# A change to a kernel

A Trainium2 kernel in raw Bass. Each change is traced through the code before it is run; then its result is given, and at the end why.

## The inputs

From the reference program:

~~~python
kernel_name = 'mk_metaformer_d1_conv_nchw768_r4_93a065'
~~~

The reference program's inputs, by name, type and shape:

~~~text
x: float32 [8, 192, 16, 16]
L0_conv_Wq: float32 [192, 192]
L0_conv_Wk: float32 [192, 192]
L0_conv_Wv: float32 [192, 192]
L0_conv_Wb: float32 [192, 12]
L0_conv_Wo: float32 [192, 192]
L0_ffn_gate_w: float32 [8, 192]
L0_ffn_gate_b: float32 [8]
L0_ffn_w_fc: float32 [8, 768, 192]
L0_ffn_b_fc: float32 [8, 768]
L0_ffn_w_proj: float32 [8, 192, 768]
L0_ffn_b_proj: float32 [8, 192]
~~~

## The kernel

This version passes the check below. Parts that the changes do not touch are left out, as marked.

~~~python
from contextlib import ExitStack
import concourse.bass as bass
from concourse import mybir
B, C, L = 8, 192, 256
TP = 128
NT = B * L // TP
H, D, CH = 12, 16, 16
NC = L // CH
HC = C // 2
KVW = 2 * H * D
QBW = H * D + H
E, HID = 8, 768
# ... lines 13 to 31 left out
INVERSE = {4: (0, 4), 5: (4, 7), 6: (7, 10), 7: (10, 15)}
LATER = {0: (0, 3), 1: (3, 6), 2: (6, 8), 3: (8, 10), 4: (10, 15)}
LH = H // HS
ONE = 1
WSCALE = 64.0
GSCALE = 1024.0
SPILL = 2 * TP
STATISTICS = 7
def program(nc, x, consts, wqkvb, wo, gate, wfc, bias, wproj, out):
    f32, f16 = mybir.dt.float32, mybir.dt.float16
    ALU, ACT, AX = mybir.AluOpType, mybir.ActivationFunctionType, mybir.AxisListType
    ds = bass.ds
    ctx = ExitStack()
    with ctx:
        def sb(name, shape, dt=f32):
            return ctx.enter_context(nc.sbuf_tensor(name, shape, dt))
        semaphores = []
        early = ctx.enter_context(ExitStack())
        held_by = [ctx]
        def sem(name):
            semaphores.append(held_by[0].enter_context(nc.semaphore(name)))
            return semaphores[-1]
        s_cst = sem("s_cst")
        def sem2(name):
            return [sem(f"{name}{u}") for u in range(2)]
        def dram(name, shape, dt=f32):
            return nc.dram_tensor(name, shape, dt, kind="Internal").ap()
        d_kv = dram("d_kv", (NT, TP, KVW))
        d_n = dram("d_n", (NT, TP, C))
        d_pt = dram("d_pt", (NT, TP, 2 * C))
        d_q = dram("d_q", (NT, TP, C))
        d_x = dram("d_x", (TP, NT, 2 * C), f16)
        d_b = dram("d_b", (2, E * (HID + C)), f16)
        cst = sb("cst", [128, CW])
        ident = cst[:, ID0:ID0 + 128]
        x_sb = sb("x_sb", [128, NT, C])
        r_sb = sb("r_sb", [128, NT, C])
        st_sb = sb("st_sb", [128, NT, 6])
        mean = sb("mean", [128, NT])
        rstd = sb("rstd", [128, NT])
# ... lines 72 to 77 stand in the diff
        wol = sb("wol", [HC, 2, C], f16)
        ps = ctx.enter_context(nc.psum_tensor("ps", [128, 8, 512], f32))
        w_up = [sb(f"w_up{k}", [128, E, HID], f16) for k in range(5)]
        pjh = sb("pjh", [128, E, HB * C], f16)
        pjl = sb("pjl", [128, E, HB * C], f16)
        u32 = mybir.dt.uint32
        CK, CI, GH = 0, 1, 2
        take = sb("take", [128, ST], u32)
        give = sb("give", [128, ST], u32)
        bpw = sb("bpw", [2, E, C], f16)
        ones = sb("ones", [128, TP], f16)
        ident16 = sb("ident16", [128, TP], f16)
        xb = [sb(f"xb{u}", [66, WIDE], f16) for u in range(2)]
        gates = sb("gates", [128, 2, NT])
        owner = sb("owner", [128, 1], mybir.dt.int32)
        count16 = sb("count16", [128, TP], f16)
        row16 = sb("row16", [128, NT], f16)
        gth = sb("gth", [HC + 1, 2, E], f16)
        gtl = sb("gtl", [HC + 1, 2, E], f16)
        gts = sb("gts", [HC + 1, 2, E])
        bq = sb("bq", [64, E * (HID + C) // 64])
        bqh = sb("bqh", [64, E * (HID + C) // 64], f16)
        bql = sb("bql", [64, E * (HID + C) // 64], f16)
        tri = sb("tri", [128, TP], f16)
        bridge = ctx.enter_context(ExitStack())
        def sbb(name, shape, dt=f32):
            return bridge.enter_context(nc.sbuf_tensor(name, shape, dt))
        DEEP = 2
        last_n = sbb("last_n", [128, CH, LH, CH])
        last_m = sbb("last_m", [128, CH, LH, CH])
        prod = sbb("prod", [128, LH * CH * CH // 4])
        spare = w_up[4][:, E - 3:E, :].rearrange("p e n -> p (e n)").bitcast(f32)
        nw = [spare[:, u * C:(u + 1) * C].rearrange("p (a r i) -> p a r i", a=3, r=4) for u in range(2)]
        ptw = [spare[:, 2 * (u + 1) * C:2 * (u + 2) * C].rearrange("p (a r i) -> p a r i", a=3, r=4) for u in range(2)]
        mtc = [sbb(f"mtc{v}", [128, H, CH]) for v in range(DEEP)]
        kvt = [sbb(f"kvt{v}", [128, H, 2 * D]) for v in range(DEEP)]
        qt = [sbb(f"qt{v}", [128, H, D]) for v in range(DEEP)]
        pt = [sbb(f"pt{v}", [128, H, 2 * CH]) for v in range(DEEP)]
# ... lines 116 to 141 left out
        def eliminate(eng, math, lane_n, lane_m, m, done, first):
            rows, w = CH - 1 - m, m + 1
            pr = prod[:, 0:rows * LH * w].rearrange("p (i h j) -> p i h j", i=rows, h=LH)
            below = lane_m[:, 0:w, :, m + 1:CH].rearrange("p j h i -> p i h j")
            if first + 2 * m:
                eng.wait_ge(done, first + 2 * m)
            math.tensor_tensor(
                pr, lane_n[:, m + 1:CH, :, m].unsqueeze(3).broadcast_to([128, rows, LH, w]),
                lane_m[:, 0:w, :, m].rearrange("p j h -> p h j").unsqueeze(1).broadcast_to([128, rows, LH, w]),
                ALU.mult).then_inc(done, 1)
            eng.wait_ge(done, first + 2 * m + 1)
            math.tensor_tensor(below, below, pr, ALU.subtract).then_inc(done, 1)
        held_by[0] = early
        PARTS = ((0, 4), (4, NT))
        s_x, s_w, s_wo = sem2("s_x"), sem("s_w"), sem("s_wo")
        s_bn = sem("s_bn")
        s_dv = sem("s_dv")
        s_eps = sem("s_eps")
        started = [0]
        def start_at_one(eng, end=None):
            end = len(semaphores) if end is None else end
            for s in semaphores[started[0]:end]:
                eng.sem_inc(s, ONE)
            started[0] = end
        def by_constant(eng, *values):
            for value in values:
                if not isinstance(value, int):
                    eng.compute_val(ONE + value)
            eng.wait_ge(s_cst, 16)
        def norm_statistics(chain, eps, lo, hi):
            me, mo = st_sb[:, lo:hi, 1], st_sb[:, lo:hi, 4]
            mn, ta, tb = mean[:, lo:hi], tmpa[:, lo:hi], tmpb[:, lo:hi]
            chain(nc.vector.tensor_tensor(mn, me, mo, ALU.add))
            chain(nc.vector.tensor_scalar(mn, mn, 0.5, None, ALU.mult))
            chain(nc.vector.tensor_tensor(ta, me, mn, ALU.subtract))
            chain(nc.vector.tensor_tensor(ta, ta, ta, ALU.mult))
# ... lines 178 to 183 stand in the diff
            tw = [sbm(f"tw{u}", [128, 2, C]) for u in range(2)]
            tTh = [sbm(f"tTh{u}", [HC, 2, 2, TP], f16) for u in range(2)]
            tTl = [sbm(f"tTl{u}", [HC, 2, 2, TP], f16) for u in range(2)]
            wqkvb_sb = sbm("wqkvb_sb", [HC, 2, KVW + QBW])
            wqh = sbm("wqh", [HC, 2, KVW + QBW], f16)
            wql = sbm("wql", [HC, 2, KVW + QBW], f16)
            kvw = [sbm(f"kvw{u}", [128, 2, H, 2 * D]) for u in range(3)]
            qw = [sbm(f"qw{u}", [128, 2, H, D]) for u in range(3)]
            qn = [sbm(f"qn{u}", [128, 2, H, 2 * D]) for u in range(2)]
            sqw = [sbm(f"sqw{u}", [128, 2, 2 * H, D]) for u in range(2)]
            ssw = [sbm(f"ssw{u}", [128, 2, 2 * H]) for u in range(2)]
            rnw = [sbm(f"rnw{u}", [128, 2, 2 * H]) for u in range(2)]
            kqT = [sbm(f"kqT{u}", [128, 3, 2, TP]) for u in range(2)]
            part = [w_up[3][:, j, :].bitcast(f32).rearrange("p (s a r i) -> p s a r i", s=2, a=3, r=4) for j in range(2)]
            early_s = sbm("early_s", [1, 1])
            lane_n, lane_m = lanes_in
            t_ready, t_added, tT_filled, tT_high, tT_out = (sem("t_ready"), sem("t_added"), sem("tT_filled"),
                                                            sem("tT_high"), sem("tT_out"))
            wq_high, wq_low = sem("wq_high"), sem("wq_low")
            kv_done, qb_done, kv_out, qb_out = sem("kv_done"), sem("qb_done"), sem("kv_out"), sem("qb_out")
            sq_done, sm_done, ss_done, rn_done, kn_done, q_in = (sem("sq_done"), sem("sm_done"), sem("ss_done"),
                                                                 sem("rn_done"), sem("kn_done"), sem("q_in"))
            s_rs = sem("s_rs")
            kT_filled, qT_filled, kT_out, qT_out = (sem("kT_filled"), sem("qT_filled"), sem("kT_out"),
                                                    sem("qT_out"))
            g_done, p_ready, part_out, nb_in, n_ready = (sem2("g_done"), sem("p_ready"), sem("part_out"), sem("nb_in"),
                                                         sem2("n_ready"))
            st_n, st_pt = sem2("st_n"), sem2("st_pt")
            st_kv, st_q = ([sem(f"{name}{u}") for u in range(3)] for name in ("st_kv", "st_q"))
            pads = sem("pads")
            s_inv = sem("s_inv")
            ln_ld = sem("ln_ld")
            scores = ps[:, 4:8, 0:3 * 64].rearrange("p r (a s i) -> p a r s i", a=3, s=2)
            with nc.Block() as block:
                @block.sync
                def _(sp):
                    for part, (lo, hi) in enumerate(PARTS):
                        sp.dma_start(x_sb[:, lo:hi, :], x.rearrange("p (t c) -> p t c", t=NT)[:, lo:hi, :])\
                            .then_inc(s_x[part], 16)
                        if part == 0:
# ... lines 224 to 226 left out
                    def store_kvq(b):
                        sp.wait_ge(kn_done, b + 1)
# ... lines 229 to 240 left out
                                         nw[j][:, :, :, :].rearrange("p a r i -> p (a r i)")).then_inc(st_n[j] if b + 1 < B else end_n, 16)
                            sp.wait_ge(p_ready, 2 * b + j + 1)
                            sp.dma_start(d_pt[2 * b + j, :, :],
                                         ptw[j][:, :, :, :].rearrange("p a r i -> p (a r i)")).then_inc(st_pt[j] if b + 1 < B else end_p, 16)
                        if b == 3:
                            for j in range(2):
                                sp.wait_ge(st_n[j], 16 * (b + 1))
                            load_lanes(sp, lane_n, 0, ln_ld)
                        if b == 5:
                            for c in range(DEEP):
                                load_kv(sp, c)
                                load_q(sp, c)
                                load_p(sp, c)
                    sp.wait_ge(s_inv, 2 * (CH - 1))
                    for c in range(DEEP):
                        load_inverse(sp, c)
                    sp.wait_ge(s_wo, 16)
                    for u in range(3):
                        sp.wait_ge(st_kv[u], 16 * len(range(u, B, 3)))
                        sp.wait_ge(st_q[u], 16 * len(range(u, B, 3)))
                    for u in range(2):
                        sp.wait_ge(st_pt[u], 16 * (B - 1))
                        sp.wait_ge(st_n[u], 16 * (B - 1))
                @block.gpsimd
                def _(pool):
                    nc.gpsimd.memset(eps_c[:, :], -0.5).then_inc(s_eps, 1)
                    for u in range(2):
                        nc.gpsimd.memset(qn[u][:, :, :, :], 0.0).then_inc(pads, 1)
                    def unit_lanes(q):
                        lanes = (lane_m, last_m)[q]
                        nc.gpsimd.memset(lanes[:, :, :, :], 0.0).then_inc(pads, 1)
                        pool.wait_ge(pads, 2 + (CH + 1) * q + 1)
                        for j in range(CH):
                            nc.gpsimd.memset(lanes[:, j, :, j], 1.0).then_inc(pads, 1)
                    def residual(b):
# ... lines 276 to 295 stand in the diff
                    def inverse(b):
                        lo, hi = INVERSE[b]
                        if lo == 0:
                            pool.wait_ge(pads, 2 + CH + 1)
# ... lines 300 to 318 stand in the diff
                            dense_q(b + 1)
                        if b in INVERSE:
                            inverse(b)
                @block.scalar
                def _(act):
                    act.wait_ge(s_eps, 1)
                    nc.scalar.activation(early_s[:, :], eps_c[0:1, 0:1], ACT.Silu)
                    act.wait_ge(s_w, 16)
                    nc.scalar.activation(wqh[:, :, :], wqkvb_sb[:, :, :], ACT.Copy, scale=WSCALE)
                    nc.scalar.activation(wqkvb_sb[:, :, :], wqkvb_sb[:, :, :], ACT.Copy, scale=WSCALE).then_inc(wq_high, 1)
                    def out_tT(b):
                        act.wait_ge(tT_filled, b + 1)
                        if b >= 2:
                            act.wait_ge(qb_done, 2 * b - 2)
                        nc.scalar.activation(tTh[b % 2][:, :, :, :].rearrange("p a b n -> p (a b n)"),
                                             ps[0:HC, 0, :], ACT.Copy).then_inc(tT_high, 1)
                    def out_kvq(b, j):
                        u = b % 3
                        act.wait_ge(kv_done, 2 * b + j + 1)
                        if j == 0 and b >= 3:
                            act.wait_ge(st_kv[u], 16 * (b // 3))
                            act.wait_ge(st_q[u], 16 * (b // 3))
                            act.wait_ge(kT_filled, 2 * b - 4)
                        nc.scalar.activation(kvw[u][:, j, :, :].rearrange("p h d -> p (h d)"),
                                             ps[:, 2, 0:KVW], ACT.Silu, scale=1.0 / WSCALE).then_inc(kv_out, 1)
                        act.wait_ge(qb_done, 2 * b + j + 1)
                        nc.scalar.activation(qw[u][:, j, :, :].rearrange("p h d -> p (h d)"),
                                             ps[:, 3, 0:C], ACT.Silu, scale=1.0 / WSCALE)
                        nc.scalar.activation(beta[:, 2 * b + j, :], ps[:, 3, C:QBW], ACT.Tanh, scale=0.5 / WSCALE)\
                            .then_inc(qb_out, 1)
                    def squares(b):
                        act.wait_ge(kv_out, 2 * b + 2)
                        act.wait_ge(qb_out, 2 * b + 2)
                        if b >= 2:
                            act.wait_ge(sm_done, b - 1)
                        nc.scalar.activation(sqw[b % 2][:, :, 0:H, :], kvw[b % 3][:, :, :, 0:D], ACT.Square)
                        nc.scalar.activation(sqw[b % 2][:, :, H:2 * H, :], qw[b % 3][:, :, :, :], ACT.Square)\
# ... lines 356 to 365 left out
                    def out_scores(b, j):
# ... lines 367 to 369 left out
                        for a in range(2):
                            last = nc.scalar.activation(part[j][:, a, :, :, :], scores[:, :, :, 0, a * CH:(a + 1) * CH],
                                                        ACT.Copy, scale=cst[:, MP0 + a:MP0 + a + 1])
                        last.then_inc(part_out, 1)
                    out_tT(0)
                    out_tT(1)
                    for b in range(2):
                        for j in range(2):
                            out_kvq(b, j)
                        squares(b)
                    out_tT(2)
                    act.wait_ge(s_cst, 16)
                    for b in range(B):
                        out_kqT(b, 0)
                        if b + 2 < B:
                            out_kvq(b + 2, 0)
                        out_kqT(b, 1)
                        out_scores(b, 0)
                        if b + 3 < B:
                            out_tT(b + 3)
                        if b + 2 < B:
                            out_kvq(b + 2, 1)
                            squares(b + 2)
                        out_scores(b, 1)
                @block.vector
                def _(dve):
                    count = [0]
                    def chain(ins):
                        count[0] += 1
                        ins.then_inc(s_dv, 1)
                        dve.wait_ge(s_dv, count[0])
                    def moments(part):
                        lo, hi = PARTS[part]
                        dve.wait_ge(s_x[part], 16)
                        for t in range(lo, hi):
                            last = nc.vector.bn_stats(st_sb[:, t, :], x_sb[:, t, :])
                        last.then_inc(s_bn, 1)
# ... lines 407 to 412 stand in the diff
                            dve.wait_ge(tT_filled, b - 1)
                            dve.wait_ge(t_added, b - 1)
                        for t in range(2 * b, 2 * b + 2):
                            last = nc.vector.tensor_scalar(tw[b % 2][:, t % 2, :], x_sb[:, t, :],
                                                           mean[:, t:t + 1], rstd[:, t:t + 1], ALU.subtract, ALU.mult)
                        last.then_inc(t_ready, 1)
                    def low_t(b):
                        u = b % 2
                        dve.wait_ge(tT_high, b + 1)
                        if b >= 2:
                            dve.wait_ge(qb_done, 2 * b - 2)
                        nc.vector.tensor_tensor(tTl[u][:, :, :, :].rearrange("p a b n -> p (a b n)"), ps[0:HC, 0, :],
                                                tTh[u][:, :, :, :].rearrange("p a b n -> p (a b n)"), ALU.subtract)\
                            .then_inc(tT_out, 1)
                    def sums(b):
                        u = b % 2
                        dve.wait_ge(sq_done, b + 1)
                        nc.vector.tensor_reduce(ssw[u][:, :, :], sqw[u][:, :, :, :], AX.X, ALU.add).then_inc(sm_done, 1)
                        nc.vector.tensor_scalar(beta[:, 2 * b:2 * b + 2, :], beta[:, 2 * b:2 * b + 2, :], 0.5, 0.5,
# ... lines 432 to 437 stand in the diff
                        nc.vector.tensor_tensor(kvw[b % 3][:, :, :, 0:D], kvw[b % 3][:, :, :, 0:D],
                                                rnw[u][:, :, 0:H].unsqueeze(3).broadcast_to([128, 2, H, D]), ALU.mult)
                        if b >= 2:
                            dve.wait_ge(qT_filled, 2 * b - 2)
                            dve.wait_ge(q_in, b - 1)
                        nc.vector.tensor_tensor(qn[u][:, :, :, 0:D], qw[b % 3][:, :, :, :],
                                                rnw[u][:, :, H:2 * H].unsqueeze(3).broadcast_to([128, 2, H, D]), ALU.mult)\
                            .then_inc(kn_done, 1)
                    def masked_q(b, j):
                        dve.wait_ge(g_done[j], b + 1)
                        if b:
                            dve.wait_ge(st_pt[j], 16 * b)
                        nc.vector.tensor_tensor(
                            ptw[j][:, :, :, :], scores[:, :, :, 1, :],
                            cst[:, MU0:MU0 + 32].unsqueeze(1).unsqueeze(1).broadcast_to([128, 3, 4, 32]), ALU.mult)\
                            .then_inc(p_ready, 1)
                    def scaled_k(b, j):
                        i = 2 * b + j
                        dve.wait_ge(part_out, i + 1)
                        if b:
                            dve.wait_ge(st_n[j], 16 * b)
                        nc.vector.tensor_tensor(nw[j][:, :, :, :], part[j][:, 0, :, :, :], part[j][:, 1, :, :, :], ALU.add)\
                            .then_inc(nb_in, 1)
                        dve.wait_ge(nb_in, i + 1)
                        dve.wait_ge(ss_done, b + 1)
                        nc.vector.tensor_tensor(
                            nw[j][:, :, :, :].rearrange("p a r i -> p (a r) i"),
                            nw[j][:, :, :, :].rearrange("p a r i -> p (a r) i"),
                            beta[:, i, :].unsqueeze(2).broadcast_to([128, H, CH]), ALU.mult).then_inc(n_ready[j], 1)
                    moments(0)
                    dve.wait_ge(wq_high, 1)
                    nc.vector.tensor_tensor(wql[:, :, :], wqkvb_sb[:, :, :], wqh[:, :, :], ALU.subtract).then_inc(wq_low, 1)
                    deviation(0)
                    tokens(0)
# ... lines 472 to 476 left out
                    deviation(1)
# ... lines 478 to 501 left out
                def _(pe):
# ... lines 503 to 533 left out
                    def turn_kq(b, j):
                        i = 2 * b + j
                        if j == 0:
                            pe.wait_ge(kn_done, b + 1)
# ... lines 538 to 604 left out
        with ExitStack() as scan:
            def sbs(name, shape, dt=f32):
                return scan.enter_context(nc.sbuf_tensor(name, shape, dt))
            def of(name):
                return ctx.enter_context(nc.semaphore(name))
            mb = [sbs(f"mb{u}", [128, H, 2, CH]) for u in range(2)]
# ... lines 611 to 615 left out
            ub = [sbs(f"ub{u}", [128, H, D]) for u in range(2)]
# ... lines 617 to 626 left out
            mv2, sq2 = of("mv2"), of("sq2")
# ... lines 628 to 647 left out
            with nc.Block() as block:
# ... lines 649 to 680 left out
                def _(pool):
# ... lines 682 to 685 left out
                                src.rearrange("p (g h) d -> p g h d", g=HG), cst[:, MP0 + a:MP0 + a + 1], None, ALU.mult)
                        last.then_inc(done, 1)
                    nc.gpsimd.memset(zero[:, :], 0.0).then_inc(zu, 1)
                    for c in range(NC):
                        u, v = c % 2, c % DEEP
                        pool.wait_ge(ld_kv[v], 16 * (c // DEEP + 1))
                        if c >= 2:
                            pool.wait_ge(ku_done, c - 1)
                        spread(kx[u], kvt[v][:, :, 0:D], kx_done)
                        if c == 0:
                            expert_in(pool, 0)
                            pool.wait_ge(wo_h, 1)
                            nc.gpsimd.tensor_tensor(wol[:, :, :], wo_sb[:, :, :], woh[:, :, :], ALU.subtract)\
                                .then_inc(wo_l, 1)
                            pool.wait_ge(last_ld, 16 * HS)
                        elif c % 2 == 1 and c >= 5:
                            expert_in(pool, (c - 1) // 2)
                        for m in range(*LATER.get(c, (0, 0))):
                            eliminate(pool, nc.gpsimd, last_n, last_m, m, last_inv, 0)
                    done = [0]
                    def chain(ins):
                        done[0] += 1
                        ins.then_inc(g_prep, 1)
                        pool.wait_ge(g_prep, done[0])
                    pool.wait_ge(s_gt, 32)
                    chain(nc.gpsimd.tensor_copy(gth[:, :, :], gts[:, :, :]))
                    chain(nc.gpsimd.tensor_tensor(gtl[:, :, :], gts[:, :, :], gth[:, :, :], ALU.subtract))
                    chain(nc.gpsimd.memset(ones[:, :], 1.0))
                    chain(nc.gpsimd.tensor_copy(tri[:, :], cst[:, TR0:TR0 + TP]))
                    chain(nc.gpsimd.tensor_copy(count16[:, :], cst[:, IO0:IO0 + TP]))
                    chain(nc.gpsimd.tensor_copy(row16[:, :], cst[:, DI0:DI0 + NT]))
                    chain(nc.gpsimd.tensor_scalar(bq[:, :], bq[:, :], WSCALE / 8, 8.0, ALU.mult, ALU.mult))
                    chain(nc.gpsimd.tensor_copy(bqh[:, :], bq[:, :]))
                    chain(nc.gpsimd.tensor_tensor(bql[:, :], bq[:, :], bqh[:, :], ALU.subtract))
# ... lines 720 to 728 stand in the diff
                        u, v = c % 2, c % DEEP
                        dve.wait_ge(ld_m[v], 16 * HS * (c // DEEP + 1))
                        nc.vector.tensor_tensor(mtc[v][:, :, :], mtc[v][:, :, :],
                                                beta[:, c, :].unsqueeze(2).broadcast_to([128, H, CH]), ALU.mult)\
                            .then_inc(m_beta, 1)
                        dve.wait_ge(m_beta, c + 1)
                        if c >= 2:
                            dve.wait_ge(wy_done, c - 1)
                        nc.vector.tensor_tensor(
                            mb[u][:, :, :, :], mtc[v][:, :, :].unsqueeze(2).broadcast_to([128, H, 2, CH]),
                            cst[:, MP0:MP0 + 2].unsqueeze(1).unsqueeze(3).broadcast_to([128, H, 2, CH]), ALU.mult)\
                            .then_inc(mb_done, 1)
                    def expert_low(i):
                        e, w = i // 2, i // 2 % 2
                        if i == 0:
                            dve.wait_ge(end_n, 32)
                            dve.wait_ge(end_p, 32)
                        if i % 2 == 0:
                            dve.wait_ge(fs_hi, 4 * e + 2)
                            nc.vector.scalar_tensor_tensor(w_up[3][:, e, :], fcs[w][:, 0:HID], WSCALE, w_up[0][:, e, :],
                                                           ALU.mult, ALU.subtract).then_inc(fs_lo, 1)
                        else:
                            dve.wait_ge(fs_hi, 4 * e + 4)
                            nc.vector.scalar_tensor_tensor(w_up[4][0:64, e, :], fcs[w][0:64, HID:2 * HID], WSCALE,
                                                           w_up[1][0:64, e, :], ALU.mult, ALU.subtract).then_inc(fs_lo, 1)
                            nc.vector.scalar_tensor_tensor(pjl[:, e, :], pjs[w][:, :], WSCALE, pjh[:, e, :],
                                                           ALU.mult, ALU.subtract).then_inc(fs_lo, 1)
                    def o_low(c):
                        dve.wait_ge(oh_done, c + 1)
                        if c >= 2:
                            dve.wait_ge(y_done, c - 1)
                        nc.vector.tensor_tensor(oTl[c % 2][:, :, :].rearrange("p a n -> p (a n)"), ps[0:HC, 7, 0:2 * TP],
                                                oTh[c % 2][:, :, :].rearrange("p a n -> p (a n)"), ALU.subtract)\
                            .then_inc(ol_done, 1)
                    def y_in(c):
                        dve.wait_ge(y_done, c + 1)
                        nc.vector.scalar_tensor_tensor(r_sb[:, c, :], ps[:, 7, 2 * TP:2 * TP + C], 1.0 / WSCALE, r_sb[:, c, :],
                                                       ALU.mult, ALU.add).then_inc(y_out, 1)
# ... lines 767 to 769 left out
                    spread_m(0)
                    spread_m(1)
                    for c in range(NC):
                        u = c % 2
                        dve.wait_ge(ub_done, c + 1)
                        dve.wait_ge(ws_done, c + 1)
                        if c >= 2:
                            dve.wait_ge(o_done, c - 1)
                        nc.vector.tensor_tensor(uo[u][:, :], ub[u][:, :, :].rearrange("p h d -> p (h d)"), ps[:, 5, 0:C],
                                                ALU.subtract).then_inc(u_done, 1)
                        if c:
                            o_low(c - 1)
                        if c + 2 < NC:
                            spread_m(c + 2)
                        if c + 1 < NC:
                            dve.wait_ge(ku_done, c + 1)
                            if c:
                                dve.wait_ge(o_done, c)
                            nc.vector.tensor_tensor(
                                s_sb[1 - u][:, :, :, :], state.rearrange("p b (g n) -> p b g n", n=GW),
                                cst[:, HM0:HM0 + GW].unsqueeze(1).unsqueeze(1).broadcast_to([128, 4, HG, GW]), ALU.mult)\
                                .then_inc(s_ready, 1)
                        if c >= 2:
                            expert_low(c - 2)
                        if c:
                            y_in(c - 1)
                    o_low(NC - 1)
                    expert_low(NC - 2)
                    expert_low(NC - 1)
                    y_in(NC - 1)
                    dve.wait_ge(fs_lo, 3 * E)
                    dve.wait_ge(bn_done, NC)
                    count = [0]
                    def chain(ins):
                        count[0] += 1
# ... lines 805 to 810 stand in the diff
                    def w_in(c):
                        u = c % 2
                        both = ps[:, 4, 0:KVW].rearrange("p (g h s d) -> p s g h d", g=HG, s=2, d=D)
                        act.wait_ge(wy_done, c + 1)
                        if c >= 2:
                            act.wait_ge(w_t, c - 1)
                        for a in range(2):
                            last = nc.scalar.activation(wx[u][:, :, a, :].rearrange("p g (h d) -> p g h d", d=D),
                                                        both[:, 0, :, :, :], ACT.Copy, scale=cst[:, MP0 + a:MP0 + a + 1])
                        last.then_inc(wx_done, 1)
                        if c >= 2:
                            act.wait_ge(u_done, c - 1)
                        nc.scalar.activation(ub[u][:, :, :].rearrange("p (g h) d -> p g h d", g=HG), both[:, 1, :, :, :],
                                             ACT.Copy).then_inc(ub_done, 1)
                    def spread_q(c):
                        u, v = c % 2, c % DEEP
                        act.wait_ge(ld_q[v], 16 * (c // DEEP + 1))
                        if c >= 2:
                            act.wait_ge(q_t, c - 1)
                        for a in range(2):
                            last = nc.scalar.activation(qx[u][:, :, a, :].rearrange("p g (h d) -> p g h d", d=D),
                                                        qt[v][:, :, :].rearrange("p (g h) d -> p g h d", g=HG), ACT.Copy,
                                                        scale=cst[:, MP0 + a:MP0 + a + 1])
                        last.then_inc(qx_done, 1)
                    def w_turned(c):
                        act.wait_ge(w_t, c + 1)
                        if c >= 2:
                            act.wait_ge(ws_done, c - 1)
                        nc.scalar.activation(wT[c % 2][:, :, :].rearrange("p g n -> p (g n)"), ps[:, 6, 0:HG * TP], ACT.Copy)\
                            .then_inc(w_out, 1)
                    def q_turned(c):
                        act.wait_ge(q_t, c + 1)
                        if c >= 2:
                            act.wait_ge(o_done, c - 1)
# ... lines 845 to 895 left out
                def _(pe):
# ... lines 897 to 903 left out
                    def w_and_u(c, u, n):
# ... lines 905 to 910 left out
                        for h in range(H):
# ... lines 912 to 953 left out
                    def output(c, u, n):
# ... lines 955 to 965 left out
                        for h in range(H):
# ... lines 967 to 1032 left out
        def sbr(name, shape, dt=f32):
            return route.enter_context(nc.sbuf_tensor(name, shape, dt))
# ... lines 1035 to 1056 left out
        before = sbr("before", [128, 2, E, E])
# ... lines 1058 to 1069 left out
        with nc.Block() as block:
            @block.sync
            def _(sp):
                for k, part in enumerate((bqh, bql)):
                    sp.dma_start(d_b[k:k + 1, 0:E * HID].rearrange("a (q n) -> (a q) n", q=64), part[:, 0:E * HID // 64])\
                        .then_inc(s_bp, 16)
                    sp.dma_start(d_b[k:k + 1, E * HID:E * (HID + C)].rearrange("a (q n) -> (a q) n", q=64),
                                 part[:, E * HID // 64:E * (HID + C) // 64]).then_inc(s_bp, 16)
# ... lines 1078 to 1092 left out
            def _(dve):
                def normed(r):
                    for u in range(4):
# ... lines 1096 to 1098 left out
                        nc.vector.tensor_scalar(xw[u][:, :],
                                                r_sb[:, ds(t, 1), :].rearrange("p t c -> p (t c)"),
                                                mean[:, ds(t, 1)], rstd[:, ds(t, 1)], ALU.subtract, ALU.mult)\
# ... lines 1102 to 1122 left out
                def chain(ins):
                    count[0] += 1
                    ins.then_inc(s_rt, 1)
                    dve.wait_ge(s_rt, ONE + count[0])
                def wide(ap):
                    return ap.unsqueeze(2).broadcast_to([128, NT, E])
                first = cst[:, TB0:TB0 + E].unsqueeze(1).broadcast_to([128, NT, E])
                for k in range(2):
# ... lines 1131 to 1135 left out
                    if k == 0:
                        chain(nc.vector.scalar_tensor_tensor(sc[:, :, :], sel[0], -1e30, sc[:, :, :],
                                                             ALU.mult, ALU.add))
                nc.vector.tensor_tensor(taken[:, :, :], sel[0], sel[1], ALU.add).then_inc(tk_done, 1)
# ... lines 1140 to 1142 left out
                chain(nc.vector.tensor_tensor(more[:, :, :], load[:, :].unsqueeze(2).broadcast_to([128, E, NX]),
                                              cst[:, TS0:TS0 + NX].unsqueeze(1).broadcast_to([128, E, NX]), ALU.is_gt))
                nc.vector.tensor_reduce(items[:, 0, :], more[:, :, :].rearrange("p e (j s) -> p e j s", s=2)[:, :, :, 1],
                                        AX.X, ALU.add)
                chain(nc.vector.tensor_reduce(blocks[:, :], more[:, :, :], AX.X, ALU.add))
                nc.vector.tensor_reduce(total[:, 0:1], items[:, 0, :], AX.X, ALU.add)
                chain(nc.vector.scalar_tensor_tensor(items[:, 1, :], items[:, 0, :], -2.0, blocks[:, :], ALU.mult, ALU.add))
                nc.vector.tensor_scalar(total[:, 1:2], total[:, 0:1], -1.0, float(PAIRS), ALU.mult, ALU.add)
                nc.vector.tensor_scalar(total[:, 2:3], total[:, 0:1], 2.0, None, ALU.mult)
                chain(nc.vector.tensor_tensor(before[:, :, :, :], items[:, :, :].unsqueeze(2).broadcast_to([128, 2, E, E]),
                                              cst[:, EB0:EB0 + E * E].rearrange("p (a b) -> p a b", a=E).unsqueeze(1)
                                              .broadcast_to([128, 2, E, E]), ALU.mult))
                nc.vector.tensor_scalar(limit[:, :], items[:, 0, :], float(WIDE), None, ALU.mult)
                chain(nc.vector.tensor_reduce(ahead[:, :, :], before[:, :, :, :], AX.X, ALU.add))
                nc.vector.tensor_scalar(lone[:, :], ahead[:, 1, :], total[:, 1:2], 0.0, ALU.min, ALU.max)
                nc.vector.tensor_scalar(base[:, :], ahead[:, 0, :], float(WIDE), None, ALU.mult)
                chain(nc.vector.tensor_tensor(beyond[:, :, :], ps[:, 4, 0:NT * E].rearrange("p (t e) -> p t e", e=E),
                                              limit[:, :].unsqueeze(1).broadcast_to([128, NT, E]), ALU.is_ge))
                nc.vector.scalar_tensor_tensor(lone[:, :], ahead[:, 1, :], total[:, 2:3], lone[:, :], ALU.add, ALU.add)
                nc.vector.tensor_tensor(ends[:, :], base[:, :], limit[:, :], ALU.add)
                chain(nc.vector.tensor_tensor(pos[:, :, :], ps[:, 4, 0:NT * E].rearrange("p (t e) -> p t e", e=E),
                                              base[:, :].unsqueeze(1).broadcast_to([128, NT, E]), ALU.add))
                chain(nc.vector.scalar_tensor_tensor(shift[:, :], lone[:, :], float(TP), ends[:, :], ALU.mult, ALU.subtract))
                chain(nc.vector.tensor_tensor(beyond[:, :, :], beyond[:, :, :],
                                              shift[:, :].unsqueeze(1).broadcast_to([128, NT, E]), ALU.mult))
                chain(nc.vector.tensor_tensor(pos[:, :, :], pos[:, :, :], beyond[:, :, :], ALU.add))
                nc.vector.tensor_tensor(keys[:, :, :, :], sels[:, :, :, :],
                                        pos[:, :, :].unsqueeze(1).broadcast_to([128, 2, NT, E]), ALU.mult).then_inc(keys_in, 1)
                dve.wait_ge(keys_in, ONE + 1)
                chain(nc.vector.tensor_reduce(slot_f[:, :, :], keys[:, :, :, :], AX.X, ALU.add))
                chain(nc.vector.tensor_copy(slots[:, :, :], slot_f[:, :, :]))
                nc.vector.tensor_scalar(part_u[0][:, :, :], slots[:, :, :], TP - 1, None, ALU.bitwise_and)
                chain(nc.vector.tensor_scalar(part_u[1][:, :, :], slots[:, :, :], 7, None, ALU.logical_shift_right))
                nc.vector.tensor_copy(lows[:, :, :], part_u[0][:, :, :])
                chain(nc.vector.tensor_copy(highs[:, :, :], part_u[1][:, :, :]))
                for k in range(2):
                    nc.vector.tensor_tensor(in_tile[k][:, :, :], count16[:, :].unsqueeze(1).broadcast_to([128, NT, TP]),
                                            lows[:, k, :].unsqueeze(2).broadcast_to([128, NT, TP]), ALU.is_equal)\
                        .then_inc(hot, 1)
                    chain(nc.vector.tensor_tensor(of_tile[k][:, :, CK, :],
                                                  count16[:, 0:ST].unsqueeze(1).broadcast_to([128, NT, ST]),
                                                  highs[:, k, :].unsqueeze(2).broadcast_to([128, NT, ST]), ALU.is_equal))
                    nc.vector.tensor_tensor(of_tile[k][:, :, CI, :], of_tile[k][:, :, CK, :],
                                            row16[:, :].unsqueeze(2).broadcast_to([128, NT, ST]), ALU.mult).then_inc(hot, 1)
# ... lines 1187 to 1191 left out
                chain(nc.vector.tensor_tensor(owned[0][:, :], owned[0][:, :], owned[2][:, :], ALU.add))
                chain(nc.vector.tensor_tensor(owned[0][:, :], owned[0][:, :], cst[:, IO0:IO0 + E], ALU.mult))
                chain(nc.vector.tensor_reduce(owner_f[:, :], owned[0][:, :], AX.X, ALU.add))
                chain(nc.vector.tensor_copy(owner[:, :], owner_f[:, :]))
                dve.wait_ge(ex_done, ONE + 1)
                chain(nc.vector.tensor_scalar(gates[:, 0, :], gates[:, 1, :], 1.0, None, ALU.add))
# ... lines 1198 to 1204 left out
                chain(nc.vector.scalar_tensor_tensor(give[:, :], met[:, :], 1.0, free[:, :], ALU.subtract, ALU.add))
# ... lines 1206 to 1289 left out
        with nc.Block() as block:
            @block.tensor
            def _(pe):
# ... lines 1293 to 1318 left out
                def down(s, e):
# ... lines 1320 to 1325 left out
                    nc.tensor.matmul(ps[:, 6, 0:halves * C], ones[0:2, :], bias.unsqueeze(1).broadcast_to([2, halves, C]),
# ... lines 1327 to 1360 left out
            def _(act):
# ... lines 1362 to 1364 left out
                nc.scalar.activation(early_g[:, :], eps_c[0:1, 0:1], ACT.Gelu_apprx_tanh)
# ... lines 1366 to 1378 left out
            def _(dve):
# ... lines 1380 to 1389 left out
                for k in range(2):
                    for at, g in enumerate((g_high, g_low)):
                        nc.vector.tensor_tensor(of_tile[k][:, :, GH + at, :], of_tile[k][:, :, CK, :],
                                                g[:, k, :].unsqueeze(2).broadcast_to([128, NT, ST]), ALU.mult)\
# ... lines 1394 to 1398 left out
                nc.vector.tensor_tensor(slot_gate[:, :], by_slot[:, 0, :], by_slot[:, 1, :], ALU.add).then_inc(g_cols, 1)
# ... lines 1400 to 1421 left out
            def _(pool):
# ... lines 1423 to 1429 left out
                for s in range(SL):
# ... lines 1431 to 1437 left out
                    for half, at in enumerate(units(s)):
                        pool.wait_ge(yo_done, ONE + at + 1)
                        nc.gpsimd.indirect_dma_start(out, bass.IndirectOffsetOnAxis(ap=give[:, at:at + 1], axis=0),
                                                     yo[s % YB][:, half, :], None, compute_op=ALU.add)\
# ... lines 1442 to 1466 left out
def kernel(**inputs):
# ... lines 1468 to 1473 left out
    def halves_and_bias(w, bias):
        full = np.zeros((HC + 1, 2, w.shape[1]), w.dtype)
# ... lines 1476 to 1478 left out
    by_head = lambda w: w.reshape(C, H, D)
# ... lines 1480 to 1496 left out
    args = [nc.dram_tensor(k, v.shape, f32, kind="ExternalInput").ap() for k, v in arrays.items()]
# ... lines 1498 to 1502 left out
~~~

## The check

Each version is built for the chip and then run in the instruction-level simulator with its race detector on. The run must end, and the outputs must be finite and agree with the reference within bounds. A version can fail by a data race, a semaphore race, a deadlock, NaN or inf, wrong values, a read of memory that it has not written, or a refusal by the build. The simulator fills memory that was never written with NaN and refuses most reads of bytes that still belong to an earlier tile. The race detector takes semaphore waits and drains, with what follows from them, as order. Queue order serves between TensorE's matmuls and transposes, except in the row-tile case below; on another engine it does not order a compute instruction's write after an earlier compute instruction's read, whatever the distance. It also counts as data races, when nothing orders them, two engines on one PSUM bank and 32-partition quadrant, reads included; two matmuls from different row tiles of one tiling mode into one bank and quadrant; and two Pool instructions in which different Q7 cores both read or both write the same 16 partitions, the cores being counted from each operand's start partition. A wait on an engine's compute instruction covers its earlier compute instructions. Most reads of SBUF or PSUM bytes last written under another tensor's name are refused, padding included.

## Change 1, to the kernel above

~~~diff
--- before.py
+++ after.py
@@ -72,6 +72,7 @@
         tmpa = sb("tmpa", [128, NT])
         tmpb = sb("tmpb", [128, NT])
         eps_c = sb("eps_c", [128, 1])
+        root = [[sb(f"root{u}{v}", [128, 4 * H if u else NT]) for v in range(2)] for u in range(2)]
         beta = sb("beta", [128, NT, H])
         wo_sb = sb("wo_sb", [HC, 2, C])
         woh = sb("woh", [HC, 2, C], f16)
@@ -178,6 +179,19 @@
             chain(nc.vector.tensor_tensor(tb, st_sb[:, lo:hi, 2], st_sb[:, lo:hi, 5], ALU.add))
             chain(nc.vector.scalar_tensor_tensor(ta, tb, 1.0 / C, ta, ALU.mult, ALU.add))
             chain(nc.vector.tensor_scalar(ta, ta, eps, None, ALU.add))
+        def inverse_root(chain, work, y, x):
+            i32 = mybir.dt.int32
+            n = x.shape[1]
+            a, b = work[0][:, 0:n], work[1][:, 0:n]
+            chain(nc.vector.tensor_scalar(a.bitcast(i32), x.bitcast(i32), 1, None, ALU.logical_shift_right))
+            chain(nc.vector.tensor_scalar(a.bitcast(i32), a.bitcast(i32), -1, 0x5f3759df, ALU.mult, ALU.add))
+            for k in range(3):
+                chain(nc.vector.tensor_tensor(b, a, a, ALU.mult))
+                chain(nc.vector.scalar_tensor_tensor(b, x, -0.5, b, ALU.mult, ALU.mult))
+                last = nc.vector.scalar_tensor_tensor(y if k == 2 else a, b, 1.5, a, ALU.add, ALU.mult)
+                if k < 2:
+                    chain(last)
+            return last
         with ExitStack() as mix:
             def sbm(name, shape, dt=f32):
                 return mix.enter_context(nc.sbuf_tensor(name, shape, dt))
@@ -276,20 +290,6 @@
                         pool.wait_ge(t_ready, b + 1)
                         nc.gpsimd.tensor_tensor(r_sb[:, 2 * b:2 * b + 2, :], x_sb[:, 2 * b:2 * b + 2, :],
                                                 tw[b % 2][:, :, :], ALU.add).then_inc(t_added, 1)
-                    def deviation(part):
-                        lo, hi = PARTS[part]
-                        pool.wait_ge(s_dv, STATISTICS * (part + 1))
-                        pool.wait_ge(s_eps, 1)
-                        nc.gpsimd.tensor_tensor(rstd[:, lo:hi], tmpa[:, lo:hi],
-                                                eps_c[:, 0:1].broadcast_to([128, hi - lo]), ALU.pow).then_inc(s_rs, 1)
-                    def lengths(b):
-                        u = b % 2
-                        pool.wait_ge(ss_done, b + 1)
-                        if b >= 2:
-                            pool.wait_ge(kn_done, b - 1)
-                        nc.gpsimd.tensor_tensor(rnw[u][:, :, :].rearrange("p t h -> p (t h)"),
-                                                ssw[u][:, :, :].rearrange("p t h -> p (t h)"),
-                                                eps_c[:, 0:1].broadcast_to([128, 4 * H]), ALU.pow).then_inc(rn_done, 1)
                     def dense_q(b):
                         pool.wait_ge(kn_done, b + 1)
                         nc.gpsimd.tensor_copy(qw[b % 3][:, :, :, :], qn[b % 2][:, :, :, 0:D]).then_inc(q_in, 1)
@@ -300,19 +300,14 @@
                             pool.wait_ge(ln_ld, 16 * HS)
                         for m in range(lo, hi):
                             eliminate(pool, nc.gpsimd, lane_n, lane_m, m, s_inv, 0)
-                    deviation(0)
                     residual(0)
                     residual(1)
                     unit_lanes(0)
-                    deviation(1)
-                    lengths(0)
                     residual(2)
                     unit_lanes(1)
                     dense_q(0)
                     residual(3)
                     for b in range(B):
-                        if b + 1 < B:
-                            lengths(b + 1)
                         if b + 4 < B:
                             residual(b + 4)
                         if b + 1 < B:
@@ -407,6 +402,8 @@
                         dve.wait_ge(s_bn, part + 1)
                         norm_statistics(chain, 1e-6, lo, hi)
                     def deviation(part):
+                        lo, hi = PARTS[part]
+                        inverse_root(chain, root[0], rstd[:, lo:hi], tmpa[:, lo:hi]).then_inc(s_rs, 1)
                         dve.wait_ge(s_rs, part + 1)
                     def tokens(b):
                         if b >= 2:
@@ -432,6 +429,9 @@
                                                 ALU.mult, ALU.add)
                         dve.wait_ge(sm_done, b + 1)
                         nc.vector.tensor_scalar(ssw[u][:, :, :], ssw[u][:, :, :], 1e-6, None, ALU.add).then_inc(ss_done, 1)
+                        dve.wait_ge(ss_done, b + 1)
+                        inverse_root(chain, root[1], rnw[u][:, :, :].rearrange("p t h -> p (t h)"),
+                                     ssw[u][:, :, :].rearrange("p t h -> p (t h)")).then_inc(rn_done, 1)
                     def norm(b):
                         u = b % 2
                         dve.wait_ge(rn_done, b + 1)
@@ -720,9 +720,6 @@
                     chain(nc.gpsimd.tensor_copy(ident16[:, :], ident))
                     for u in range(2):
                         chain(nc.gpsimd.memset(xb[u][64:66, :], 1.0))
-                    pool.wait_ge(mv2, STATISTICS)
-                    nc.gpsimd.tensor_tensor(rstd[:, :], tmpa[:, :], eps_c[:, 0:1].broadcast_to([128, NT]), ALU.pow)\
-                        .then_inc(sq2, 1)
                 @block.vector
                 def _(dve):
                     def spread_m(c):
@@ -805,6 +802,7 @@
                         ins.then_inc(mv2, 1)
                         dve.wait_ge(mv2, count[0])
                     norm_statistics(chain, 1e-5, 0, NT)
+                    inverse_root(chain, root[0], rstd[:, :], tmpa[:, :]).then_inc(sq2, 1)
                     dve.wait_ge(sq2, 1)
                 @block.scalar
                 def _(act):
~~~

### Trace

1. Hunks in the diff's order.
 - 72: adds `root[0][0..1]`, [128, NT] f32, and `root[1][0..1]`, [128, 4*H] f32.
 - 178: adds `inverse_root`, a shift-and-subtract seed with three Newton steps on work tensors, `y` and `x`.
 - 276: removes Pool `deviation` and `lengths`, with waits on `s_dv`, `s_eps`, `ss_done`, `kn_done` and increments of `s_rs`, `rn_done`.
 - 300: removes their calls.
 - 407: DVE `deviation` computes `rstd[:, lo:hi]` and increments `s_rs`.
 - 432: DVE `sums` computes `rnw[u]` and increments `rn_done`.
 - 720: removes the Pool wait on `mv2` and its `rstd` write.
 - 805: DVE computes all of `rstd` and increments `sq2`.

2. Space. NT = 8*256/128 = 16 and H = 12. The work tensors take 2*64 + 2*192 = 512 bytes per partition. The constant width `CW`, `HB` and many scan tensors are left out, so a total cannot be formed. The growth is small.

3. Shapes. Is `n` right? `tmpa[:, 0:4]` gives 4, `tmpa[:, 4:16]` gives 12, and the scan call gives 16, all within NT = 16. `ssw[u]` is [128, 2, 24] and is rearranged to [128, 48], and `root[1]` is 4*H = 48 wide. `rnw[u]` has the same shape. Every shape matches. The bitcasts are f32 to i32, of equal width, on unit-stride slices, and stay under the same tensor's name. All operands are in SBUF and begin at partition 0, so no pair of inputs starts in different quadrants.

4. The seed. The first operation is `x.bitcast(i32), 1, None, ALU.logical_shift_right`. The Trainium skill says that logical shifts in raw-bit mode are exact on the 32-bit lane. For x = 1.0 the bits are 0x3f800000, and the shift gives 0x1fc00000, about 5.33e8. The second operation is arithmetic: `-1, 0x5f3759df, ALU.mult, ALU.add`. Does fp32 arithmetic spoil it? The skill's Vector page gives exact integers only below 2^24. Here 5.33e8 is rounded to a multiple of 32, and 1597463007 to a multiple of 128. The result near 1.06e9 is rounded to a multiple of 64. The combined error is on the order of a hundred units in the bit pattern, about 1e-5 relative in the seed. The seed method itself is off by up to about 3.4 percent, so this loss is immaterial. The result is below 2^31 and converts to int32 without saturation. It is positive for every positive normal x.

5. Could the integer immediates be taken as raw patterns in the arithmetic operation? The skill says that an instruction immediate is fp32 whatever the dtype of the other scalar, and raw only in bit-vector mode. The shift and the mult/add are separate instructions, so no instruction mixes the two modes. The values are then -1.0 and about 1.5974630e9. How the builder encodes a Python int for an arithmetic operation is not printed, which leaves a small residue of risk.

6. Newton steps. Each trip computes b = a*a, then b = (x * -0.5) * b, then a = (b + 1.5) * a, which is a(1.5 - 0.5 x a^2). That is the iteration for x^(-1/2). An error of 3.4e-2 goes to about 1.7e-3, then about 4.5e-6, then fp32 rounding. At k = 2 the destination is `y`. The old `pow` with `eps_c` = -0.5 gave the same function. x is variance plus eps, or a sum of squares plus 1e-6, so it is positive in both uses. The last result differs from `pow` only by rounding.

7. Order inside `inverse_root`. Each DVE step reads the preceding result, and the skill warns that the DRAIN does not make a same-engine read-after-write safe. The calls of `chain` number 2 + 3*2 + 2 = 10, each followed by a wait on its own count. Only the last instruction at k = 2 is unchained, and it is returned. In-place operations (`a` over `a`, `b` over `b`) have identical patterns for input and output. Every earlier step is waited for before the next is issued.

8. Part 0 of `deviation`. `norm_statistics` makes 7 chained operations (six printed in full or in the diff's context, the one beside them matching `STATISTICS = 7`), so `s_dv` stands at 7 and `tmpa[:, 0:4]` is complete. The ten chained steps raise it to 17, and the returned instruction increments `s_rs` to 1. `dve.wait_ge(s_rs, part + 1)` waits for 1 before `tokens(0)` reads `rstd`. For part 1 the waits continue from `count[0]`, and `s_rs` reaches 2. The same closure counter serves `moments`, `deviation` and `sums`, so absolute counts stay aligned. The removed wait at `STATISTICS * (part + 1)`, which would have met a wrong value at part 1, is gone with its block. No other printed line waits on `s_dv` with a constant.

9. Can part 1 overwrite `root[0]` while part 0's last operation still reads it? Queue order would not cover that write after a read. The wait for `s_rs` = 1 lies between them and closes it. `rstd[:, 4:16]` is disjoint from the slice 0:4 that `tokens(0)` and `tokens(1)` read.

10. `sums(b)`. `ss_done` is incremented by the in-place `ssw` addition, and the new `dve.wait_ge(ss_done, b + 1)` precedes the read. At b = 0 the waited value is 1; at b = 3 it is 4; at b = 7 it is 8. The last operation increments `rn_done` to b + 1, which `norm(b)` awaits. DVE is the sole printed incrementer of both, so no two increments compete for a wait.

11. Reuse in `sums`. Does `sums(b + 1)` write `root[1]` while the last operation of `sums(b)` reads it? Before its first `root[1]` write it waits for `sm_done` = b + 2, raised by a later DVE instruction. A wait on an engine's compute instruction covers its earlier compute instructions, so the read is finished even if `norm(b)` is not yet issued.

12. The removed Pool wait on `kn_done` protected `rnw[u]` against the reader `norm(b - 2)`. That reader is on DVE too. With `norm(b - 2)` issued before `sums(b)`, the same `sm_done` wait and the ten chained waits cover it before the final write to `rnw[u]`. The call order is in left-out lines, but the old `lengths(b)` also required `kn_done` at b - 1 before `rn_done` could reach b + 1. The rewrite of `ssw[u]` two batches later lies behind all the chained waits of batch b + 1.

13. Did Pool rely on the removed waits? `residual(b)` still waits on `t_ready` b + 1, which DVE raises after `s_x` and `s_rs`; batch 2 is the first to use part 1 and its tokens need `moments(1)`. `dense_q(b)` waits on `kn_done` b + 1, and `inverse` keeps its `pads` and `ln_ld` waits. `unit_lanes` has its own `pads` wait. Nothing printed leans on the old ones.

14. Deadlock. DVE used to wait on Pool for `s_rs` and `rn_done`; both now come from DVE's own earlier instructions. That removes two cross-engine edges and adds none. `s_eps` is still raised by Pool and awaited by ACT.

15. Scan tail. `norm_statistics(chain, 1e-5, 0, NT)` ends with `mv2` awaited at 7. `inverse_root` carries it to 17, and its last operation raises `sq2` to 1, which `dve.wait_ge(sq2, 1)` consumes. Pool's old `sq2` increment is gone, so one increment meets one wait. Mix readers of `rstd` and `root` lie before the wait chain of this block on the same engine. Later readers of `rstd` follow that wait on DVE.

16. Weighing. The riskiest new access is the reuse of `root[1]` between batches, closed by `dve.wait_ge(sm_done, b + 1)`. The remaining doubts are the encoding of integer immediates in an arithmetic operation and 512 bytes in a total that cannot be formed. No fault follows from the printed lines, so the forecast is a pass.

Verdict before the run: it passes the check (chance of passing: 84 in 100).

### Result

The version passed the check. It also gave the right result on a Trainium2 chip.

## Why change 1 passed

A near version failed with a data race:

~~~text
RaceCondition: Single-core race (core 0)
WRITE(root0) without proper synchronization with prior op READ(root0) which is DVE instruction #62, but this WRITE is only synchronized with DVE instructions through #61.
Prior Instruction I-724 : DVE TensorScalarPtr wait:S[s_dv]>=34 out=[dt.float32@rnw0_set:[[48, 128], [1, 48]]] in=[dt.float32@root1_set:[[48, 128], [1, 48]], 1.5, dt.float32@root0_set:[[48, 128], [1, 48]]] op0=AluOpType.add reverse0=False op1=AluOpType.mult reverse1=False apply_transpose=False is_tensor_scalar_addr=False is_scalar_tensor_tensor=True is_tensor_tensor_scan=False negate_second_output=False  update:S[rn_done]++1
[cut]
~~~

From that version to this one (the hunks that bear on the fault; one other is left out):

~~~diff
--- before.py
+++ after.py
@@ -73,5 +73,5 @@
         tmpb = sb("tmpb", [128, NT])
         eps_c = sb("eps_c", [128, 1])
-        root_a, root_b = (sb(f"root{u}", [128, 4 * H]) for u in range(2))
+        root = [[sb(f"root{u}{v}", [128, 4 * H if u else NT]) for v in range(2)] for u in range(2)]
         beta = sb("beta", [128, NT, H])
         wo_sb = sb("wo_sb", [HC, 2, C])
@@ -180,8 +180,8 @@
             chain(nc.vector.scalar_tensor_tensor(ta, tb, 1.0 / C, ta, ALU.mult, ALU.add))
             chain(nc.vector.tensor_scalar(ta, ta, eps, None, ALU.add))
-        def inverse_root(chain, y, x):
+        def inverse_root(chain, work, y, x):
             i32 = mybir.dt.int32
             n = x.shape[1]
-            a, b = root_a[:, 0:n], root_b[:, 0:n]
+            a, b = work[0][:, 0:n], work[1][:, 0:n]
             chain(nc.vector.tensor_scalar(a.bitcast(i32), x.bitcast(i32), 1, None, ALU.logical_shift_right))
             chain(nc.vector.tensor_scalar(a.bitcast(i32), a.bitcast(i32), -1, 0x5f3759df, ALU.mult, ALU.add))
@@ -404,5 +404,5 @@
                     def deviation(part):
                         lo, hi = PARTS[part]
-                        inverse_root(chain, rstd[:, lo:hi], tmpa[:, lo:hi]).then_inc(s_rs, 1)
+                        inverse_root(chain, root[0], rstd[:, lo:hi], tmpa[:, lo:hi]).then_inc(s_rs, 1)
                         dve.wait_ge(s_rs, part + 1)
                     def tokens(b):
@@ -431,5 +431,5 @@
                         nc.vector.tensor_scalar(ssw[u][:, :, :], ssw[u][:, :, :], 1e-6, None, ALU.add).then_inc(ss_done, 1)
                         dve.wait_ge(ss_done, b + 1)
-                        inverse_root(chain, rnw[u][:, :, :].rearrange("p t h -> p (t h)"),
+                        inverse_root(chain, root[1], rnw[u][:, :, :].rearrange("p t h -> p (t h)"),
                                      ssw[u][:, :, :].rearrange("p t h -> p (t h)")).then_inc(rn_done, 1)
                     def norm(b):
~~~

The weak place is the last step of `inverse_root`: it is returned without `chain`, so it still reads both work tensors when the next call may start. The check states that queue order on the Vector engine does not order a write after an earlier read.

In the near version both callers shared `root_a, root_b`. The message names the read: `rnw0`, `root1`, 1.5, `root0`, waiting `S[s_dv]>=34`. The count is 7 + 10 for part 0, 7 for part 1's statistics and 10 for `sums(0)`, which makes 34, so `sums(0)` came before `deviation(1)`. The later writer is not named; likely it is the first shift of `deviation(1)`. Waits on `s_dv` reach only the instruction before the read (#61 against #62), and nothing waits on `rn_done` in between.

The passing version gives `deviation` `root[0]` and `sums` `root[1]`. Within the mix part, each set then meets only its own caller. For `root[0]`, `dve.wait_ge(s_rs, part + 1)` completes the last reader. For `root[1]`, `dve.wait_ge(sm_done, b + 1)` in the next `sums` waits on a later Vector instruction, and a wait covers earlier ones. The scan's call uses `root[0]`, already drained.

The trace in hindsight. The forecast was right. Steps 9 and 11 decided it: they close reuse within each work set. Neither asks why there are two sets; the hand-over from `sums` to `deviation`, which broke the near version, was not examined.

Step 8 is false in "six printed in full or in the diff's context": all seven chained operations of `norm_statistics` are printed. Step 14 is false in "removes two cross-engine edges": besides `s_rs` and `rn_done`, `sq2` also moves from Pool to DVE, and Pool's waits on `s_dv`, `ss_done` and `mv2` go too, with the wait on `kn_done` in `lengths` (the one in `dense_q` stays).

Step 12 rested partly on left-out call order. The result settles the doubts of steps 2 and 5: the space fits, and the integer immediates work in simulator and on the chip.

To carry over. When a helper with shared scratch leaves its last instruction unchained, check for each ordered pair of its callers on the same Vector queue that some wait or explicit drain covers that last read before the next call's first write, or that the callers use different scratch.
